# A change to a kernel

A Trainium2 kernel in raw Bass for eight cores. Each change is traced through the code before it is run; then its result is given, and at the end why.

## The inputs

From the reference program:

~~~python
kernel_name = 'mk_sandwich_d1_jaxref_1024_fbf93a'
def setup_inputs(seed: int = 0):
    np.random.seed(seed)
    _w = jnp.asarray
    def _L0_attn_setup():
        import jax, jax.numpy as jnp
        import numpy as np
        SHIFTS = (-32, -16, -4, -1, 1, 4, 16, 32)
        LN_EPS = 1e-05
        key = jax.random.key(seed)
        k_x, k_g, k_v, k_gm, k_bt = jax.random.split(key, 5)
        B, L, D = (4, 4096, 1024)
        n = len(SHIFTS) + 1
        scale = 1.0 / np.sqrt(D)
        x = jax.random.normal(k_x, (B, L, D), dtype=jnp.float32)
        gate_W = jax.random.normal(k_g, (n * D, D), dtype=jnp.float32) * scale
        value_W = jax.random.normal(k_v, (D, D), dtype=jnp.float32) * scale
        gamma = jnp.ones((D,), dtype=jnp.float32)
        beta = jnp.zeros((D,), dtype=jnp.float32)
        return {'x': x, 'gate_W': gate_W, 'value_W': value_W, 'gamma': gamma, 'beta': beta}
    _L0_attn_in = _L0_attn_setup()
    def _L0_ffn_setup():
        import jax, jax.numpy as jnp
        import numpy as np
        B, S, D_MODEL, D_HIDDEN = (4, 2048, 1024, 4096)
        def act_quant(x):
            scale = 127.0 / jnp.clip(jnp.max(jnp.abs(x), axis=-1, keepdims=True), 1e-05)
            return jnp.clip(jnp.round(x * scale), -128, 127) / scale
        def weight_quant(w):
            scale = 1.0 / jnp.clip(jnp.mean(jnp.abs(w)), 1e-05)
            return jnp.clip(jnp.round(w * scale), -1, 1) / scale
        def bit_linear(x, w):
            xq = x + jax.lax.stop_gradient(act_quant(x) - x)
            wq = w + jax.lax.stop_gradient(weight_quant(w) - w)
            return jnp.einsum('bsd,hd->bsh', xq, wq)
        def depthwise_conv1d(x_bcl, w, b):
            y = jax.lax.conv_general_dilated(x_bcl, w, window_strides=(1,), padding=[(1, 1)], dimension_numbers=('NCH', 'OIH', 'NCH'), feature_group_count=x_bcl.shape[1])
            return y + b[None, :, None]
        key = jax.random.key(seed)
        ks = jax.random.split(key, 5)
        lim1 = 1.0 / np.sqrt(D_MODEL)
        lim2 = 1.0 / np.sqrt(D_HIDDEN)
        limc = 1.0 / np.sqrt(3.0)
        return {'x': jax.random.normal(ks[0], (B, S, D_MODEL), dtype=jnp.float32), 'w1': jax.random.uniform(ks[1], (D_HIDDEN, D_MODEL), jnp.float32, -lim1, lim1), 'conv_w': jax.random.uniform(ks[2], (D_HIDDEN, 1, 3), jnp.float32, -limc, limc), 'conv_b': jax.random.uniform(ks[3], (D_HIDDEN,), jnp.float32, -limc, limc), 'w2': jax.random.uniform(ks[4], (D_MODEL, D_HIDDEN), jnp.float32, -lim2, lim2)}
    _L0_ffn_in = _L0_ffn_setup()
    _d = {
        "L0_attn_x": _L0_attn_in["x"],
        "L0_attn_gate_W": _L0_attn_in["gate_W"],
        "L0_attn_value_W": _L0_attn_in["value_W"],
        "L0_attn_gamma": _L0_attn_in["gamma"],
        "L0_attn_beta": _L0_attn_in["beta"],
        "L0_ffn_w1": _L0_ffn_in["w1"],
        "L0_ffn_conv_w": _L0_ffn_in["conv_w"],
        "L0_ffn_conv_b": _L0_ffn_in["conv_b"],
        "L0_ffn_w2": _L0_ffn_in["w2"],
    }
    _x0 = _d["L0_attn_x"]
    _d["L0_attn_x"] = jax.random.normal(jax.random.fold_in(jax.random.key(seed), 1), (4, 8192, 1024), dtype=_x0.dtype)
    del _x0
    return _d
~~~

## The kernel

This version passes the check below. Parts that the changes do not touch are left out, as marked.

~~~python
import contextlib
import numpy as np
import ml_dtypes
import concourse.bass as bass
import concourse.mybir as mybir
from concourse.bass_utils import run_bass_kernel_spmd
F32 = mybir.dt.float32
BF16 = mybir.dt.bfloat16
I16 = mybir.dt.int16
U16 = mybir.dt.uint16
F8 = mybir.dt.float8e4
ALU = mybir.AluOpType
AF = mybir.ActivationFunctionType
AX = mybir.AxisListType
B, SEQ, D = 4, 8192, 1024
DC = D // 128
H = 4096
HC = H // 128
NJ = 9
SHIFTS = [0, -32, -16, -4, -1, 1, 4, 16, 32]
LN_EPS = 1e-5
MAGIC = 1.5 * 2.0 ** 23
CT = 4096
NT = CT // 128
XR = CT + 128
HALO = NT
KR = CT + 16
V_ORDER = [HALO] + list(range(NT))
NV = len(V_ORDER)
NSTART = 10
GROUPS = [list(range(8)) + [HALO]] + [list(range(8 * g, 8 * g + 8)) for g in range(1, 4)]
V_POS = [list(range(NSTART))] + [[8 * g + 2 + i for i in range(8) if 8 * g + 2 + i < NV] for g in range(1, 4)]
NU = 10 * len(GROUPS)
STEPS = []
USTART = []
V_STEP = {}
G_STEP = {}
G_NUM = []
_q0 = 0
for _g, _tiles in enumerate(GROUPS):
    USTART.append(len(STEPS))
    for _k in V_POS[_g]:
        V_STEP[_k] = len(STEPS)
# ... lines 44 to 46 left out
        for _i, _t in enumerate(_tiles):
# ... lines 48 to 51 left out
NS = len(STEPS)
USTART.append(NS)
TP_BEFORE = {0: [0, 1, 2]}
for _k in range(3, NSTART):
    TP_BEFORE[_k - 2] = [_k]
for _g in range(1, 4):
    for _i, _k in enumerate(V_POS[_g]):
        _s = G_STEP[_g - 1, NJ - 1, _i + 2] if _i < 6 else USTART[10 * _g] + _i - 6
        TP_BEFORE.setdefault(_s, []).append(_k)
P_NUM = {}
T_NUM = {}
VR_NUM = {}
VR_USER = []
_p = 0
for _s in range(NS):
    for _k in TP_BEFORE.get(_s, ()):
        T_NUM[_k] = _p
        _p += 1
        if _k >= NSTART:
            VR_NUM["t", _k] = len(VR_USER)
            VR_USER.append(("t", _k))
    P_NUM[_s] = _p
    _p += 1
    if STEPS[_s][0] == "g":
        VR_NUM["g", _s] = len(VR_USER)
        VR_USER.append(("g", _s))
NPS = _p
P_OFF = (2 - NPS) % 4
def bank(p):
    return 2 * ((p + P_OFF) % 4)
def steps_done(s):
    return P_NUM[s - 1] + 1
def tiles_done(k):
    return T_NUM[k] + 1
NG = len(G_NUM)
NQ = NV
CHAIN_TILE = [t for tiles in GROUPS for t in tiles]
HQ = CHAIN_TILE.index(HALO)
HP, HN = 98, D // 4
CHAIN_OF = {t: q for q, t in enumerate(CHAIN_TILE)}
ADDS = []
for _s in G_NUM:
    ADDS.append((ADDS[-1] if ADDS else 0) + (1 if STEPS[_s][2] else 0))
NACC = 17
SPACE = 7
LAST = [max(n for n in range(NG) if STEPS[G_NUM[n]][5] == q) for q in range(NQ)]
CSTART = [G_STEP[STEPS[G_NUM[n]][1], NJ - 1, 0] + 2 + SPACE * STEPS[G_NUM[n]][3] for n in LAST]
CHAIN_AT = {c: q for q, c in enumerate(CSTART)}
C_SQ_A, C_D1, C_D2, C_SQ_B, C_RES, C_OUT, C_SQ, C_MAX, C_X3, C_K3, C_KOUT = 2, 4, 6, 9, 12, 14, 15, 17, 21, 23, 25
LN_AT = {}
for _g in range(1, 4):
    for _i, _k in enumerate(V_POS[_g]):
        LN_AT[USTART[10 * (_g - 1)] + (12 if _g == 1 else 6) + 8 * _i] = _k
NW = 64
NWF = 4
ABS_AT = {92 + 3 * c // 2: c for c in range(NW)}
T_TOT = max(ABS_AT) + 4
QUANT_AT = {T_TOT + 7 + 7 * c // 4: c for c in range(NW)}
T_QEND = max(QUANT_AT)
F0 = NS
PER = [384] * 10 + [256]
NP = len(PER)
PT0 = [384 * p for p in range(NP)]
NTT = [n // 128 for n in PER]
LAG = 2
W1T = HC * NP
FT = HC * (NP + LAG)
TAIL = 12
def y_done(p, tt):
    return HC * (p + LAG) + (HC * tt + HC - 1) // NTT[p]
Y_TILES = [(p, tt) for p in range(NP) for tt in range(NTT[p])]
Y_AT = {y_done(p, tt): y for y, (p, tt) in enumerate(Y_TILES)}
def build_program():
    nc = bass.Bass("TRN2", target_bir_lowering=False)
    stack = contextlib.ExitStack()
    x_d = nc.dram_tensor("x_tm", [XR, D], F32, kind="ExternalInput").ap()
    gate_d = nc.dram_tensor("gate_prep", [NJ, 128, DC, D], F32, kind="ExternalInput").ap()
    value_d = nc.dram_tensor("value_prep", [128, DC, D], F32, kind="ExternalInput").ap()
    w1_d = nc.dram_tensor("w1_prep", [HC, 128, D], F32, kind="ExternalInput").ap()
    w2_d = nc.dram_tensor("w2_prep", [HC, 128, D], F32, kind="ExternalInput").ap()
    convw_d = nc.dram_tensor("conv_prep", [128, 3 * HC], F32, kind="ExternalInput").ap()
    convb_d = nc.dram_tensor("convb_prep", [128, HC], F32, kind="ExternalInput").ap()
    gamma_d = nc.dram_tensor("gamma_prep", [128, D], F32, kind="ExternalInput").ap()
    beta_d = nc.dram_tensor("beta_prep", [128, D], F32, kind="ExternalInput").ap()
    identf_d = nc.dram_tensor("identf", [128, 128], F32, kind="ExternalInput").ap()
    identb_d = nc.dram_tensor("identb", [128, 128], BF16, kind="ExternalInput").ap()
    onesf_d = nc.dram_tensor("onesf", [128, 128], F32, kind="ExternalInput").ap()
    mask_d = nc.dram_tensor("mask", [2, 1], F32, kind="ExternalInput").ap()
    out_d = nc.dram_tensor("out_tm", [CT, D], F32, kind="ExternalOutput").ap()
    v_d = nc.dram_tensor("v_dram", [XR, D], BF16, kind="Internal").ap()
    x1_d = nc.dram_tensor("x1_dram", [NT, 128, D], BF16, kind="Internal").ap()
    vw_d = nc.dram_tensor("vw_dram", [128, DC, D], BF16, kind="Internal").ap()
    gw_d = nc.dram_tensor("gw_dram", [NJ, 128, DC, D], BF16, kind="Internal").ap()
    x2_d = nc.dram_tensor("x2_dram", [CT, D], F32, kind="Internal").ap()
    k3_d = nc.dram_tensor("k3_dram", [KR, D], BF16, kind="Internal").ap()
    m1_d = nc.dram_tensor("m1_dram", [128, HC, D // 2], BF16, kind="Internal").ap()
    m2_d = nc.dram_tensor("m2_dram", [128, HC, D // 2], BF16, kind="Internal").ap()
    top = [17408]
    def alloc(name, shape, dtype, at=None):
        off = top[0] if at is None else at
        t = nc.alloc_sbuf_tensor_at(name, shape, dtype, offset=off)
        end = off + ((int(np.prod(shape[1:])) * mybir.dt.size(dtype) + 31) & ~31)
        if at is None:
            top[0] = end
        return t, off
    identf, _ = alloc("identf_s", [128, 128], F32)
    identb, _ = alloc("identb_s", [128, 128], BF16)
    onesf, _ = alloc("onesf_s", [128, 128], F32)
    convw, _ = alloc("convw_s", [128, 3 * HC], F32)
    cw, _ = alloc("cw_s", [128, 3 * HC], F32)
    convb, _ = alloc("convb_s", [128, HC], F32)
    mask, _ = alloc("mask_s", [2, 1], F32)
    exps, _ = alloc("exps_s", [128, 12], F32)
    nhalf, half, mone, magic = (exps[:, 3 * i:3 * i + 3] for i in range(4))
    st6, _ = alloc("st6", [128, 4, 12], F32)
    mv_v, _ = alloc("mv_v", [128, NV, 2], F32)
    mv_y, _ = alloc("mv_y", [128, NT, 2], F32)
# ... lines 169 to 172 left out
    hmx, _ = alloc("hmx", [128, NP, 3], F32)
    hM, _ = alloc("hM", [128, NP, 3], F32)
    hR, _ = alloc("hR", [128, NP, 3], F32)
    hS, _ = alloc("hS", [128, NP, 3], F32)
    c2, _ = alloc("c2", [128, NP, 3], F32)
    wpart, _ = alloc("wpart", [128, NW], F32)
    wsum, _ = alloc("wsum", [128, 2], F32)
    wtot, _ = alloc("wtot", [128, 2], F32)
    wmean, _ = alloc("wmean", [128, 2], F32)
    ws, _ = alloc("ws", [128, 2], F32)
    wq2, _ = alloc("wq2", [128, 1], F32)
    gamma, _ = alloc("gamma_s", [128, D], F32)
    beta, _ = alloc("beta_s", [128, D], F32)
    wf, wf_off = alloc("wf", [128, NWF, D], F32)
    gate_t, gate_off = alloc("gate_t", [128, 2, DC, D], BF16)
    x1T, x1_off = alloc("x1T", [128, 9, DC, 128], BF16)
    wq8, _ = alloc("wq8", [128, 4, D], F8)
    xv, xv_off = alloc("xv", [128, D], F32)
    x1b, _ = alloc("x1b", [128, D], BF16)
    hx, _ = alloc("hx", [128, DC, 2], BF16)
    acc, acc_off = alloc("acc", [128, NACC, D], F32)
    acch, _ = alloc("acch", [128, HN], F32, at=top[0])
    top[0] += 2304
    vr, vr_off = alloc("vr", [128, 6, D], BF16)
    gr, _ = alloc("gr", [128, 3, D], BF16)
    pr, _ = alloc("pr", [128, 3, D], BF16)
    xt, _ = alloc("xt", [128, 2, D], F32)
    sq, _ = alloc("sq", [128, D], F32)
    kb, _ = alloc("kb", [128, 2, D], BF16)
    mfin, _ = alloc("mfin", [128, 384], BF16)
    diag, _ = alloc("diag", [128, 3, 128], F32)
    junk, _ = alloc("junk", [128, D], BF16)
    assert top[0] <= 229376, top[0]
    m1_t, _ = alloc("m1_t", [128, HC, D], F8, at=wf_off)
    m2_t, _ = alloc("m2_t", [128, HC, D], F8, at=gate_off + 16384)
# ... lines 208 to 212 left out
    yt, _ = alloc("yt", [128, 2, D], F32, at=acc_off + 14 * 4096)
    cv, _ = alloc("cv", [128, 4, 384], F32, at=xv_off)
    abt, _ = alloc("abt", [128, 4, 384], U16, at=x1_off + 8 * 2048)
    mt, _ = alloc("mt", [128, 4, 384], BF16, at=x1_off + 8 * 2048 + 3072)
    ps = nc.alloc_psum_tensor("ps", [128, 8, 512], F32)
    def semaphore(n):
        return stack.enter_context(nc.semaphore(n))
    def semaphores(n, k):
        return [semaphore(f"{n}{i}") for i in range(k)]
    s_const, s_idb, s_kpad, s_m2l, s_xv, s_x1s, s_gmb = (semaphore(n) for n in ("const", "idb", "kpad", "m2l", "xv", "x1s", "gmb"))
    s_hmv, s_hsu = (semaphore(n) for n in ("hmv", "hsu"))
    s_val, s_xld, s_vst = semaphores("val", 4), semaphores("xld", 6), semaphores("vst", 3)
    s_vld, s_gld, s_gst, s_gsw = semaphores("vld", 6), semaphores("gld", 2), semaphores("gst", 2), semaphores("gsw", 2)
    s_wld, s_wst, s_xt = semaphores("wld", NWF), semaphores("wst", 4), semaphores("xt", 2)
    s_x2st, s_kst, s_m1l, s_k3w = semaphores("x2st", NACC), semaphores("kst", 2), semaphores("m1l", 2), semaphores("k3w", 2)
    s_out = semaphores("outst", 2)
    s_mm, s_wtp, s_w1, s_mtr, s_sbc, s_wmm = (semaphore(n) for n in ("mm", "wtp", "w1", "mtr", "sbc", "wmm"))
    s_ev, s_sqa, s_sqb, s_sqr, s_x3, s_rnd, s_wab, s_wtc, s_wrnd, s_tap, s_silu, s_yev = (
        semaphore(n) for n in ("ev", "sqa", "sqb", "sqr", "x3", "rnd", "wab", "wtc", "wrnd", "tap", "silu", "yev"))
    s_x1b, s_mvv, s_hx, s_bn, s_prod, s_add, s_d1, s_d2, s_p3, s_mx, s_k3 = (
        semaphore(n) for n in ("x1b", "mvv", "hx", "bn", "prod", "add", "d1", "d2", "p3", "mx", "k3"))
    s_wsum, s_wcl, s_wq8, s_st1, s_st2, s_and, s_max, s_fold, s_hmx, s_diag, s_qi, s_qc, s_mvy, s_yad = (
        semaphore(n) for n in ("wsum", "wcl", "wq8", "st1", "st2", "and", "max", "fold", "hmx", "diag", "qi", "qc", "mvy", "yad"))
    s_ini, s_pl, s_rv, s_na, s_nb, s_nc, s_ra, s_rb, s_ab, s_wsc, s_hS, s_yab = (
        semaphore(n) for n in ("ini", "pl", "rv", "na", "nb", "nc", "ra", "rb", "ab", "wsc", "hS", "yab"))
    def v_rows(t):
        return [(16, 0, 48), (CT + 32, 48, 128)] if t == HALO else [(64 + 128 * t, 0, 128)]
    def tile_p(t):
        return 2 if t == HALO else 128
    def token_rows(ap, t, shift):
        if t == HALO:
            return ap[63 + shift:64 + CT + shift + 1:CT + 1, :]
        return ap[64 + 128 * t + shift:192 + 128 * t + shift, :]
    def x1_slot(k):
        return 8 if k == 0 else (k - 1) % 9
    def vr_free(m):
        kind, at = VR_USER[m]
        return (s_mm, tiles_done(at)) if kind == "t" else (s_prod, STEPS[at][6] + 1)
    def vld_done(m):
        return 16 * sum(2 if VR_USER[r][0] == "g" and STEPS[VR_USER[r][1]][4] == HALO else 1 for r in range(m % 6, m + 1, 6))
    def w_chunk(c):
        return w1_d[c] if c < HC else w2_d[c - HC]
    def m_chunk(c):
        return m1_d[:, c, :] if c < HC else m2_d[:, c - HC, :]
    def wld_done(c, second):
        return 16 * (c // NWF + 1 + (NW // NWF if second else 0))
    def vst_done(k):
        n = [0, 0, 0]
        for r in range(k + 1):
            n[V_STEP[r] % 3] += 32 if r == 0 else 16
        return list(enumerate(n))
    def v_needed(t, j):
        if t == HALO:
            return 1 if SHIFTS[j] > 0 else 0
        if SHIFTS[j] == 0:
            return t + 1
        return t + 1 if SHIFTS[j] < 0 or t == NT - 1 else t + 2
    def x2st_done(q):
        return 16 * len([r for r in range(q + 1) if r % NACC == q % NACC and CHAIN_TILE[r] != HALO])
    with nc.Block() as block:
        @block.sync
        def _(E):
            E.dma_start(out=identb[:], in_=identb_d).then_inc(s_idb, 16)
            for o, i in ((identf[:], identf_d), (onesf[:], onesf_d), (convw[:], convw_d),
                         (convb[:], convb_d), (mask[:], mask_d)):
                E.dma_start(out=o, in_=i).then_inc(s_const, 16)
            stored = [-1]
            def load_v(s):
                for k in TP_BEFORE.get(s, ()):
                    if k >= NSTART:
                        m = VR_NUM["t", k]
                        E.wait_ge(*vr_free(m - 6))
                        E.wait_ge(s_x1s, 16 * (k - NSTART + 1))
                        E.dma_start(out=vr[:, m % 6, :], in_=x1_d[V_ORDER[k]]).then_inc(s_vld[m % 6], 16)
                if s < NS and STEPS[s][0] == "g":
                    _, _, j, _, t, _, _ = STEPS[s]
                    m = VR_NUM["g", s]
                    if m >= 6:
                        E.wait_ge(*vr_free(m - 6))
                    k = v_needed(t, j)
                    if k > stored[0]:
                        for slot, value in vst_done(k):
                            E.wait_ge(s_vst[slot], value)
                        stored[0] = k
                    if t == HALO:
                        for r in range(2):
                            row = 63 + SHIFTS[j] + (CT + 1) * r
                            E.dma_start(out=vr[r:r + 97:32, m % 6, 0:HN],
                                        in_=v_d[row:row + 1, :].rearrange("o (g c) -> (o g) c", c=HN)).then_inc(s_vld[m % 6], 16)
                    else:
                        E.dma_start(out=vr[:, m % 6, :], in_=token_rows(v_d, t, SHIFTS[j])).then_inc(s_vld[m % 6], 16)
            for tick in range(5, F0 + FT + TAIL):
# ... lines 305 to 317 left out
                if tick == 30:
# ... lines 319 to 384 left out
        def _(E):
            made = [0]
            def step(instr):
                instr.then_inc(s_pl, 1)
                made[0] += 1
                E.wait_ge(s_pl, made[0])
            def deviation(k):
                E.wait_ge(s_mvv, k + 1)
                step(E.tensor_scalar(cols["t0"][:, k:k + 1], mv_v[:, k, 1:2], LN_EPS, None, ALU.add))
                E.tensor_tensor(cols["rv"][:, k:k + 1], cols["t0"][:, k:k + 1], nhalf[:, 0:1], ALU.pow).then_inc(s_rv, 1)
# ... lines 395 to 399 left out
            E.memset(magic, MAGIC).then_inc(s_ini, 1)
            E.wait_ge(s_ini, 1)
            for k in range(NSTART):
                deviation(k)
                if k == 4:
                    E.dma_start(out=gate_t[:, 1], in_=gate_d[0]).then_inc(s_gsw[1], 16)
            for tick in range(5, F0 + FT + TAIL):
# ... lines 407 to 417 left out
                if q is not None:
                    P = tile_p(CHAIN_TILE[q])
# ... lines 420 to 425 left out
                if q is not None:
                    P = tile_p(CHAIN_TILE[q])
# ... lines 428 to 431 left out
                if q is not None:
                    P = tile_p(CHAIN_TILE[q])
# ... lines 434 to 436 left out
                if q is not None:
                    P = tile_p(CHAIN_TILE[q])
# ... lines 439 to 443 left out
                if q is not None:
                    P = tile_p(CHAIN_TILE[q])
# ... lines 446 to 448 left out
                if q is not None:
                    P = tile_p(CHAIN_TILE[q])
# ... lines 451 to 454 left out
                if q is not None:
                    P = tile_p(CHAIN_TILE[q])
# ... lines 457 to 466 left out
                if tick == T_TOT + 1:
                    E.wait_ge(s_wtc, 1)
# ... lines 469 to 494 left out
        def _(E):
            sets = [0]
            freed = {}
            def stats(src, P):
                s = sets[0]
                if s - 4 in freed:
                    E.wait_ge(*freed[s - 4])
                E.bn_stats(st6[0:P, s % 4, 0:6], src(0))
                E.bn_stats(st6[0:P, s % 4, 6:12], src(1)).then_inc(s_bn, 1)
                sets[0] += 1
                return s
            def aggr(s, out, P, sem, count):
                E.wait_ge(s_bn, s + 1)
                E.bn_aggr(out, st6[0:P, s % 4, :]).then_inc(sem, 1)
                freed[s] = (sem, count)
            def make_x1b(k, out, x):
                E.wait_ge(s_rv, k + 1)
                E.tensor_scalar(out, x, mv_v[:, k, 0:1], cols["rv"][:, k:k + 1], ALU.subtract, ALU.mult).then_inc(s_x1b, 1)
            def start_x1b(k):
                if k >= 3:
                    E.wait_ge(s_mm, tiles_done(k - 3))
                make_x1b(k, pr[:, k % 3, :], acc[:, k % 6, :])
            for k in range(NSTART):
                E.wait_ge(s_xld[k % 6], 16 * (k // 6 + 1) + (16 if k % 6 == 0 else 0))
                s = stats(lambda h: acc[:, k % 6, 512 * h:512 * h + 512], 128)
# ... lines 520 to 522 left out
                if k == 4:
# ... lines 524 to 529 left out
            for tick in range(F0 + FT + TAIL):
                f = tick - F0
                if tick < NS and STEPS[tick][0] == "g":
                    _, _, j, _, t, q, n = STEPS[tick]
                    P = tile_p(t)
                    m = VR_NUM["g", tick]
                    E.wait_ge(s_ev, steps_done(tick + 1))
                    E.wait_ge(s_vld[m % 6], vld_done(m))
                    if t == HALO:
                        if j and n >= 3:
                            E.wait_ge(s_add, ADDS[n - 3])
                        E.tensor_tensor(pr[0:HP, n % 3, 0:HN] if j else acch[0:HP, :], gr[0:HP, tick % 3, 0:HN], vr[0:HP, m % 6, 0:HN],
                                        ALU.mult).then_inc(s_prod, 1)
                    elif j == 0:
# ... lines 544 to 546 left out
                        E.tensor_tensor(acc[0:P, q % NACC, :], gr[0:P, tick % 3, :], vr[0:P, m % 6, :], ALU.mult).then_inc(s_prod, 1)
                    else:
# ... lines 549 to 552 left out
                        E.tensor_tensor(pr[0:P, n % 3, :], gr[0:P, tick % 3, :], vr[0:P, m % 6, :], ALU.mult).then_inc(s_prod, 1)
# ... lines 554 to 558 left out
                if 1 <= tick <= NS and STEPS[tick - 1][0] == "g" and STEPS[tick - 1][2]:
                    _, _, _, _, t, q, m = STEPS[tick - 1]
                    P = tile_p(t)
# ... lines 562 to 593 left out
                if q is not None:
                    P = tile_p(CHAIN_TILE[q])
# ... lines 596 to 601 left out
                if q is not None:
                    P = tile_p(CHAIN_TILE[q])
# ... lines 604 to 608 left out
                if q is not None:
                    P = tile_p(CHAIN_TILE[q])
# ... lines 611 to 615 left out
                if q is not None:
                    P = tile_p(CHAIN_TILE[q])
# ... lines 618 to 620 left out
                if q is not None:
                    P = tile_p(CHAIN_TILE[q])
# ... lines 623 to 632 left out
                c = QUANT_AT.get(tick - 2)
                if c is not None:
                    E.wait_ge(s_wrnd, c + 1)
                    E.tensor_scalar(wf[:, c % NWF, :], wf[:, c % NWF, :], MAGIC + 1, MAGIC - 1, ALU.min, ALU.max).then_inc(s_wcl, 1)
                c = QUANT_AT.get(tick - 3)
                if c is not None:
                    E.wait_ge(s_wcl, c + 1)
                    if c >= 4:
                        E.wait_ge(s_wst[c % 4], 16 * (c // 4))
                    E.tensor_scalar(wq8[:, c % 4, :], wf[:, c % NWF, :], MAGIC, None, ALU.subtract, saturate=False).then_inc(s_wq8, 1)
# ... lines 643 to 718 left out
        def _(E):
            junked = []
            def store_v(s):
                k = STEPS[s][1]
                E.wait_ge(s_ev, steps_done(s + 1))
                for r, lo, hi in v_rows(V_ORDER[k]):
                    E.dma_start(out=v_d[r:r + hi - lo, :], in_=gr[lo:hi, s % 3, :]).then_inc(s_vst[s % 3], 16)
            def load_x(k):
                if k < NSTART:
                    s = k % 6
                    if k >= 6:
                        E.wait_ge(s_x1b, k - 5)
                    for r, lo, hi in v_rows(V_ORDER[k]):
                        E.dma_start(out=acc[lo:hi, s, :], in_=x_d[r:r + hi - lo, :]).then_inc(s_xld[s], 16)
            for k in range(4):
                load_x(k)
            E.wait_ge(s_ini, 1)
            E.activation(junk[:, 0:1], exps[:, 0:1], AF.Sigmoid)
            for tick in range(F0 + FT + TAIL):
                f = tick - F0
                if tick == T_TOT:
                    E.wait_ge(s_wtp, 1)
                    u = bank(P_NUM[tick])
                    E.copy(wtot[:], ps[:, u, 0:2]).then_inc(s_wtc, 1)
                for k in TP_BEFORE.get(tick, ()):
# ... lines 744 to 748 left out
                    load_x(k + 4)
                if tick < NS:
# ... lines 751 to 753 left out
                    if s >= 3:
                        if STEPS[s - 3][0] == "v":
                            E.wait_ge(s_vst[s % 3], vst_done(STEPS[s - 3][1])[s % 3][1])
                        else:
                            E.wait_ge(s_prod, STEPS[s - 3][6] + 1)
                    if STEPS[s][0] == "v":
                        E.activation(gr[:, s % 3, :], ps[:, u:u + 2, :], AF.Copy).then_inc(s_ev, 1)
                    else:
                        if STEPS[s][4] == HALO:
                            E.activation(gr[0:HP, s % 3, 0:HN], ps[0:HP, u, 0:HN], AF.Sigmoid).then_inc(s_ev, 1)
                        else:
                            E.activation(gr[:, s % 3, :], ps[:, u:u + 2, :], AF.Sigmoid).then_inc(s_ev, 1)
                if 1 <= tick <= NS and STEPS[tick - 1][0] == "v":
                    store_v(tick - 1)
                for u in range(10):
                    if tick == USTART[u] + 3:
# ... lines 770 to 813 left out
                c = QUANT_AT.get(tick - 5)
# ... lines 815 to 818 left out
                if q is not None:
                    P = tile_p(CHAIN_TILE[q])
# ... lines 821 to 827 left out
                if q is not None:
                    P = tile_p(CHAIN_TILE[q])
# ... lines 830 to 841 left out
                if q is not None:
                    P = tile_p(CHAIN_TILE[q])
# ... lines 844 to 849 left out
                if q is not None:
                    P = tile_p(CHAIN_TILE[q])
# ... lines 852 to 884 left out
        def _(E):
            for s in range(NS):
                for k in TP_BEFORE.get(s, ()):
# ... lines 888 to 892 left out
                    if k < NSTART:
                        E.wait_ge(s_x1b, k + 1)
                        row = pr[:, k % 3, :]
                    else:
                        m = VR_NUM["t", k]
                        E.wait_ge(s_vld[m % 6], vld_done(m))
                        row = vr[:, m % 6, :]
                    tp = ps[:, bank(p), :].bitcast(BF16)
                    for kc in range(DC):
                        mm = E.transpose(tp[:, 128 * kc:128 * kc + 128], row[:, 128 * kc:128 * kc + 128], identb[:])
                    mm.then_inc(s_mm, 1)
                u = bank(P_NUM[s])
# ... lines 905 to 912 left out
                if s == T_TOT:
                    E.wait_ge(s_const, 16 * 5)
                    E.wait_ge(s_wsum, 1)
                    E.matmul(ps[:, u, 0:2], onesf[:], wsum[:], start=True, stop=True).then_inc(s_wtp, 1)
                    E.wait_ge(s_wtc, 1)
                if STEPS[s][0] == "v":
                    k = STEPS[s][1]
                    E.wait_ge(s_ev, tiles_done(k))
# ... lines 921 to 1006 left out
        identb=np.eye(128).astype(ml_dtypes.bfloat16),
        onesf=np.ones((128, 128), dtype=np.float32))
    in_maps = []
    for core in range(8):
        b, half = core >> 1, core & 1
# ... lines 1012 to 1030 left out
        b, half = core >> 1, core & 1
# ... lines 1032 to 1034 left out
~~~

## The check

Each version is built for the chip and then run in the instruction-level simulator with its race detector on. The run must end, and the outputs must be finite and agree with the reference within bounds. A version can fail by a data race, a semaphore race, a deadlock, NaN or inf, wrong values, a read of memory that it has not written, or a refusal by the build. The simulator fills memory that was never written with NaN and refuses most reads of bytes that still belong to an earlier tile. The race detector takes semaphore waits and drains, with what follows from them, as order. Queue order serves between TensorE's matmuls and transposes, except in the row-tile case below; on another engine it does not order a compute instruction's write after an earlier compute instruction's read, whatever the distance. It also counts as data races, when nothing orders them, two engines on one PSUM bank and 32-partition quadrant, reads included; two matmuls from different row tiles of one tiling mode into one bank and quadrant; and two Pool instructions in which different Q7 cores both read or both write the same 16 partitions, the cores being counted from each operand's start partition. A wait on an engine's compute instruction covers its earlier compute instructions. Most reads of SBUF or PSUM bytes last written under another tensor's name are refused, padding included.

## Change 1, to the kernel above

~~~diff
--- before.py
+++ after.py
@@ -51,38 +51,6 @@
     _q0 += len(_tiles)
 NS = len(STEPS)
 USTART.append(NS)
-TP_BEFORE = {0: [0, 1, 2]}
-for _k in range(3, NSTART):
-    TP_BEFORE[_k - 2] = [_k]
-for _g in range(1, 4):
-    for _i, _k in enumerate(V_POS[_g]):
-        _s = G_STEP[_g - 1, NJ - 1, _i + 2] if _i < 6 else USTART[10 * _g] + _i - 6
-        TP_BEFORE.setdefault(_s, []).append(_k)
-P_NUM = {}
-T_NUM = {}
-VR_NUM = {}
-VR_USER = []
-_p = 0
-for _s in range(NS):
-    for _k in TP_BEFORE.get(_s, ()):
-        T_NUM[_k] = _p
-        _p += 1
-        if _k >= NSTART:
-            VR_NUM["t", _k] = len(VR_USER)
-            VR_USER.append(("t", _k))
-    P_NUM[_s] = _p
-    _p += 1
-    if STEPS[_s][0] == "g":
-        VR_NUM["g", _s] = len(VR_USER)
-        VR_USER.append(("g", _s))
-NPS = _p
-P_OFF = (2 - NPS) % 4
-def bank(p):
-    return 2 * ((p + P_OFF) % 4)
-def steps_done(s):
-    return P_NUM[s - 1] + 1
-def tiles_done(k):
-    return T_NUM[k] + 1
 NG = len(G_NUM)
 NQ = NV
 CHAIN_TILE = [t for tiles in GROUPS for t in tiles]
@@ -106,8 +74,37 @@
 NWF = 4
 ABS_AT = {92 + 3 * c // 2: c for c in range(NW)}
 T_TOT = max(ABS_AT) + 4
-QUANT_AT = {T_TOT + 7 + 7 * c // 4: c for c in range(NW)}
+W_STEP = T_TOT + 4
+QUANT_AT = {W_STEP + 5 + 7 * c // 4: c for c in range(NW)}
 T_QEND = max(QUANT_AT)
+TP_BEFORE = {0: [0, 1, 2]}
+for _k in range(3, NSTART):
+    TP_BEFORE[_k - 2] = [_k]
+T_NUM = {}
+P_NUM = []
+_p = 0
+for _s in range(NS):
+    for _k in TP_BEFORE.get(_s, ()):
+        T_NUM[_k] = _p
+        _p += 1
+    if _s == W_STEP:
+        W_NUM = _p
+        _p += 1
+    P_NUM.append(_p)
+    _p += 1
+NPS = _p
+def steps_done(s):
+    return P_NUM[s - 1] + 1
+def tiles_done(k):
+    return T_NUM[k] + 1
+def bank(p):
+    return 2 * ((p + 2 - NPS) % 4)
+IN_PLACE = [k for g, tiles in enumerate(GROUPS) for k in V_POS[g] if V_ORDER[k] != HALO and V_ORDER[k] in tiles]
+GR_USER = [s for s in range(NS) if STEPS[s][0] == "g" or STEPS[s][1] not in IN_PLACE]
+GR_NUM = {s: m for m, s in enumerate(GR_USER)}
+IN_PLACE_TILES = [V_ORDER[k] for k in IN_PLACE]
+VR_USER = [s for s in G_NUM if STEPS[s][2] or STEPS[s][4] not in IN_PLACE_TILES]
+VR_NUM = {s: m for m, s in enumerate(VR_USER)}
 F0 = NS
 PER = [384] * 10 + [256]
 NP = len(PER)
@@ -161,8 +158,8 @@
     cw, _ = alloc("cw_s", [128, 3 * HC], F32)
     convb, _ = alloc("convb_s", [128, HC], F32)
     mask, _ = alloc("mask_s", [2, 1], F32)
-    exps, _ = alloc("exps_s", [128, 12], F32)
-    nhalf, half, mone, magic = (exps[:, 3 * i:3 * i + 3] for i in range(4))
+    exps, _ = alloc("exps_s", [128, 15], F32)
+    nhalf, half, mone, magic, nmagic = (exps[:, 3 * i:3 * i + 3] for i in range(5))
     st6, _ = alloc("st6", [128, 4, 12], F32)
     mv_v, _ = alloc("mv_v", [128, NV, 2], F32)
     mv_y, _ = alloc("mv_y", [128, NT, 2], F32)
@@ -191,6 +188,7 @@
     x1b, _ = alloc("x1b", [128, D], BF16)
     hx, _ = alloc("hx", [128, DC, 2], BF16)
     acc, acc_off = alloc("acc", [128, NACC, D], F32)
+    accv, _ = alloc("accv", [128, NACC, 2 * D], BF16, at=acc_off)
     acch, _ = alloc("acch", [128, HN], F32, at=top[0])
     top[0] += 2304
     vr, vr_off = alloc("vr", [128, 6, D], BF16)
@@ -221,18 +219,18 @@
         return [semaphore(f"{n}{i}") for i in range(k)]
     s_const, s_idb, s_kpad, s_m2l, s_xv, s_x1s, s_gmb = (semaphore(n) for n in ("const", "idb", "kpad", "m2l", "xv", "x1s", "gmb"))
     s_hmv, s_hsu = (semaphore(n) for n in ("hmv", "hsu"))
-    s_val, s_xld, s_vst = semaphores("val", 4), semaphores("xld", 6), semaphores("vst", 3)
+    s_val, s_xld, s_x1t, s_vst = semaphores("val", 4), semaphores("xld", NSTART), semaphores("x1t", 9), semaphores("vst", 10)
     s_vld, s_gld, s_gst, s_gsw = semaphores("vld", 6), semaphores("gld", 2), semaphores("gst", 2), semaphores("gsw", 2)
     s_wld, s_wst, s_xt = semaphores("wld", NWF), semaphores("wst", 4), semaphores("xt", 2)
     s_x2st, s_kst, s_m1l, s_k3w = semaphores("x2st", NACC), semaphores("kst", 2), semaphores("m1l", 2), semaphores("k3w", 2)
     s_out = semaphores("outst", 2)
-    s_mm, s_wtp, s_w1, s_mtr, s_sbc, s_wmm = (semaphore(n) for n in ("mm", "wtp", "w1", "mtr", "sbc", "wmm"))
-    s_ev, s_sqa, s_sqb, s_sqr, s_x3, s_rnd, s_wab, s_wtc, s_wrnd, s_tap, s_silu, s_yev = (
-        semaphore(n) for n in ("ev", "sqa", "sqb", "sqr", "x3", "rnd", "wab", "wtc", "wrnd", "tap", "silu", "yev"))
+    s_mm, s_w1, s_mtr, s_sbc, s_wmm = (semaphore(n) for n in ("mm", "w1", "mtr", "sbc", "wmm"))
+    s_ev, s_sqa, s_sqb, s_sqr, s_x3, s_rnd, s_wab, s_wrnd, s_tap, s_silu, s_yev = (
+        semaphore(n) for n in ("ev", "sqa", "sqb", "sqr", "x3", "rnd", "wab", "wrnd", "tap", "silu", "yev"))
     s_x1b, s_mvv, s_hx, s_bn, s_prod, s_add, s_d1, s_d2, s_p3, s_mx, s_k3 = (
         semaphore(n) for n in ("x1b", "mvv", "hx", "bn", "prod", "add", "d1", "d2", "p3", "mx", "k3"))
-    s_wsum, s_wcl, s_wq8, s_st1, s_st2, s_and, s_max, s_fold, s_hmx, s_diag, s_qi, s_qc, s_mvy, s_yad = (
-        semaphore(n) for n in ("wsum", "wcl", "wq8", "st1", "st2", "and", "max", "fold", "hmx", "diag", "qi", "qc", "mvy", "yad"))
+    s_wsum, s_wq8, s_st1, s_st2, s_and, s_max, s_fold, s_hmx, s_diag, s_qi, s_qc, s_mvy, s_yad = (
+        semaphore(n) for n in ("wsum", "wq8", "st1", "st2", "and", "max", "fold", "hmx", "diag", "qi", "qc", "mvy", "yad"))
     s_ini, s_pl, s_rv, s_na, s_nb, s_nc, s_ra, s_rb, s_ab, s_wsc, s_hS, s_yab = (
         semaphore(n) for n in ("ini", "pl", "rv", "na", "nb", "nc", "ra", "rb", "ab", "wsc", "hS", "yab"))
     def v_rows(t):
@@ -245,11 +243,10 @@
         return ap[64 + 128 * t + shift:192 + 128 * t + shift, :]
     def x1_slot(k):
         return 8 if k == 0 else (k - 1) % 9
-    def vr_free(m):
-        kind, at = VR_USER[m]
-        return (s_mm, tiles_done(at)) if kind == "t" else (s_prod, STEPS[at][6] + 1)
+    def x1t_done(k):
+        return 16 * len([r for r in range(NSTART, k + 1) if x1_slot(r) == x1_slot(k)])
     def vld_done(m):
-        return 16 * sum(2 if VR_USER[r][0] == "g" and STEPS[VR_USER[r][1]][4] == HALO else 1 for r in range(m % 6, m + 1, 6))
+        return 16 * sum(2 if STEPS[VR_USER[r]][4] == HALO else 1 for r in range(m % 6, m + 1, 6))
     def w_chunk(c):
         return w1_d[c] if c < HC else w2_d[c - HC]
     def m_chunk(c):
@@ -257,10 +254,7 @@
     def wld_done(c, second):
         return 16 * (c // NWF + 1 + (NW // NWF if second else 0))
     def vst_done(k):
-        n = [0, 0, 0]
-        for r in range(k + 1):
-            n[V_STEP[r] % 3] += 32 if r == 0 else 16
-        return list(enumerate(n))
+        return 16 * (k // 10 + 1) + (16 if k % 10 == 0 else 0)
     def v_needed(t, j):
         if t == HALO:
             return 1 if SHIFTS[j] > 0 else 0
@@ -273,26 +267,23 @@
         @block.sync
         def _(E):
             E.dma_start(out=identb[:], in_=identb_d).then_inc(s_idb, 16)
+            for k in range(NSTART):
+                if k == 3:
+                    E.wait_ge(s_val[1], 16)
+                for r, lo, hi in v_rows(V_ORDER[k]):
+                    E.dma_start(out=acc[lo:hi, k, :], in_=x_d[r:r + hi - lo, :]).then_inc(s_xld[k], 16)
             for o, i in ((identf[:], identf_d), (onesf[:], onesf_d), (convw[:], convw_d),
                          (convb[:], convb_d), (mask[:], mask_d)):
                 E.dma_start(out=o, in_=i).then_inc(s_const, 16)
             stored = [-1]
             def load_v(s):
-                for k in TP_BEFORE.get(s, ()):
-                    if k >= NSTART:
-                        m = VR_NUM["t", k]
-                        E.wait_ge(*vr_free(m - 6))
-                        E.wait_ge(s_x1s, 16 * (k - NSTART + 1))
-                        E.dma_start(out=vr[:, m % 6, :], in_=x1_d[V_ORDER[k]]).then_inc(s_vld[m % 6], 16)
-                if s < NS and STEPS[s][0] == "g":
+                if s in VR_NUM:
                     _, _, j, _, t, _, _ = STEPS[s]
-                    m = VR_NUM["g", s]
+                    m = VR_NUM[s]
                     if m >= 6:
-                        E.wait_ge(*vr_free(m - 6))
-                    k = v_needed(t, j)
-                    if k > stored[0]:
-                        for slot, value in vst_done(k):
-                            E.wait_ge(s_vst[slot], value)
+                        E.wait_ge(s_prod, STEPS[VR_USER[m - 6]][6] + 1)
+                    for k in range(stored[0] + 1, v_needed(t, j) + 1):
+                        E.wait_ge(s_vst[k % 10], vst_done(k))
                         stored[0] = k
                     if t == HALO:
                         for r in range(2):
@@ -315,6 +306,12 @@
                     if k > NSTART:
                         E.wait_ge(s_x1b, k)
                     E.dma_start(out=xv[:], in_=token_rows(x_d, V_ORDER[k], 0)).then_inc(s_xv, 16)
+                for g in range(1, 4):
+                    for i, k in enumerate(V_POS[g]):
+                        if tick == G_STEP[g - 1, NJ - 1, i] + 2:
+                            E.wait_ge(s_mm, steps_done(G_STEP[g - 1, NJ - 1, i] + 1))
+                            E.wait_ge(s_x1s, 16 * (k - NSTART + 1))
+                            E.dma_start_transpose(out=x1T[:, x1_slot(k)], in_=x1_d[V_ORDER[k]]).then_inc(s_x1t[x1_slot(k)], 16)
                 if tick == 30:
                     E.dma_start(out=gamma[:], in_=gamma_d).then_inc(s_gmb, 16)
                     E.dma_start(out=beta[:], in_=beta_d).then_inc(s_gmb, 16)
@@ -397,11 +394,12 @@
             E.memset(nhalf, -0.5)
             E.memset(half, 0.5)
             E.memset(mone, -1.0)
+            E.memset(nmagic, -MAGIC)
             E.memset(magic, MAGIC).then_inc(s_ini, 1)
             E.wait_ge(s_ini, 1)
             for k in range(NSTART):
                 deviation(k)
-                if k == 4:
+                if k == 5:
                     E.dma_start(out=gate_t[:, 1], in_=gate_d[0]).then_inc(s_gsw[1], 16)
             for tick in range(5, F0 + FT + TAIL):
                 for u in range(2, 10):
@@ -464,8 +462,8 @@
                         E.tensor_scalar(cols["scm"][0:P, q:q + 1], cols["t5"][0:P, q:q + 1], 1.0 / 127.0, mask[0:2, 0:1], ALU.mult, ALU.mult).then_inc(s_ab, 1)
                     else:
                         E.tensor_scalar(cols["scm"][0:P, q:q + 1], cols["t5"][0:P, q:q + 1], 1.0 / 127.0, None, ALU.mult).then_inc(s_ab, 1)
-                if tick == T_TOT + 1:
-                    E.wait_ge(s_wtc, 1)
+                if tick == W_STEP + 1:
+                    E.wait_ge(s_ev, W_NUM + 1)
                     step(E.tensor_scalar(wmean[:], wtot[:], 1.0 / (H * D), 1e-5, ALU.mult, ALU.max))
                     step(E.tensor_tensor(ws[:], wmean[:], mone[:, 0:2], ALU.pow))
                     step(E.tensor_scalar(wq2[:], wmean[:, 1:2], 1.0 / 127.0, None, ALU.mult))
@@ -513,14 +511,15 @@
             def start_x1b(k):
                 if k >= 3:
                     E.wait_ge(s_mm, tiles_done(k - 3))
-                make_x1b(k, pr[:, k % 3, :], acc[:, k % 6, :])
+                make_x1b(k, pr[:, k % 3, :], acc[:, k, :])
+            E.memset(vr[0:HP, 0, 0:HN], 0.0)
             for k in range(NSTART):
-                E.wait_ge(s_xld[k % 6], 16 * (k // 6 + 1) + (16 if k % 6 == 0 else 0))
-                s = stats(lambda h: acc[:, k % 6, 512 * h:512 * h + 512], 128)
+                E.wait_ge(s_xld[k], 16 * len(v_rows(V_ORDER[k])))
+                s = stats(lambda h: acc[:, k, 512 * h:512 * h + 512], 128)
                 if k:
                     start_x1b(k - 1)
                 aggr(s, mv_v[:, k, :], 128, s_mvv, k + 1)
-                if k == 4:
+                if k == 5:
                     E.wait_ge(s_ev, tiles_done(0))
                     E.tensor_copy(hx[:], x1T[:, 8, :, 47:81:33]).then_inc(s_hx, 1)
             start_x1b(NSTART - 1)
@@ -532,25 +531,32 @@
                 if tick < NS and STEPS[tick][0] == "g":
                     _, _, j, _, t, q, n = STEPS[tick]
                     P = tile_p(t)
-                    m = VR_NUM["g", tick]
                     E.wait_ge(s_ev, steps_done(tick + 1))
-                    E.wait_ge(s_vld[m % 6], vld_done(m))
+                    g3 = GR_NUM[tick] % 3
+                    if tick in VR_NUM:
+                        m = VR_NUM[tick]
+                        E.wait_ge(s_vld[m % 6], vld_done(m))
+                        value = vr[:, m % 6, :]
+                    else:
+                        k = V_ORDER.index(t)
+                        E.wait_ge(s_vst[k % 10], vst_done(k))
+                        value = accv[:, q % NACC, D:2 * D]
                     if t == HALO:
                         if j and n >= 3:
                             E.wait_ge(s_add, ADDS[n - 3])
-                        E.tensor_tensor(pr[0:HP, n % 3, 0:HN] if j else acch[0:HP, :], gr[0:HP, tick % 3, 0:HN], vr[0:HP, m % 6, 0:HN],
+                        E.tensor_tensor(pr[0:HP, n % 3, 0:HN] if j else acch[0:HP, :], gr[0:HP, g3, 0:HN], value[0:HP, 0:HN],
                                         ALU.mult).then_inc(s_prod, 1)
                     elif j == 0:
                         if q >= NACC:
                             E.wait_ge(s_x2st[q % NACC], x2st_done(q - NACC))
                             E.wait_ge(s_k3, q - NACC + 1)
-                        E.tensor_tensor(acc[0:P, q % NACC, :], gr[0:P, tick % 3, :], vr[0:P, m % 6, :], ALU.mult).then_inc(s_prod, 1)
+                        E.tensor_tensor(acc[0:P, q % NACC, :], gr[0:P, g3, :], value[0:P, :], ALU.mult).then_inc(s_prod, 1)
                     else:
                         if n >= 3:
                             E.wait_ge(s_add, ADDS[n - 3])
                         if j == 1 and t == 0:
                             E.wait_ge(s_mm, tiles_done(NSTART - 1))
-                        E.tensor_tensor(pr[0:P, n % 3, :], gr[0:P, tick % 3, :], vr[0:P, m % 6, :], ALU.mult).then_inc(s_prod, 1)
+                        E.tensor_tensor(pr[0:P, n % 3, :], gr[0:P, g3, :], value[0:P, :], ALU.mult).then_inc(s_prod, 1)
                 if 0 <= f < W1T:
                     hc, n = f % HC, PER[f // HC]
                     E.wait_ge(s_tap, f + 1)
@@ -630,16 +636,6 @@
                     E.wait_ge(s_wab, NW)
                     E.tensor_reduce(wsum[:, 0:1], wpart[:, 0:HC], AX.X, ALU.add)
                     E.tensor_reduce(wsum[:, 1:2], wpart[:, HC:NW], AX.X, ALU.add).then_inc(s_wsum, 1)
-                c = QUANT_AT.get(tick - 2)
-                if c is not None:
-                    E.wait_ge(s_wrnd, c + 1)
-                    E.tensor_scalar(wf[:, c % NWF, :], wf[:, c % NWF, :], MAGIC + 1, MAGIC - 1, ALU.min, ALU.max).then_inc(s_wcl, 1)
-                c = QUANT_AT.get(tick - 3)
-                if c is not None:
-                    E.wait_ge(s_wcl, c + 1)
-                    if c >= 4:
-                        E.wait_ge(s_wst[c % 4], 16 * (c // 4))
-                    E.tensor_scalar(wq8[:, c % 4, :], wf[:, c % NWF, :], MAGIC, None, ALU.subtract, saturate=False).then_inc(s_wq8, 1)
                 p, r = divmod(f - 7, HC)
                 if f >= 7 and r % 4 == 0 and p < NP:
                     b, n = r // 4, PER[p]
@@ -718,55 +714,57 @@
         @block.scalar
         def _(E):
             junked = []
+            def value_rows(s):
+                k = STEPS[s][1]
+                if k in IN_PLACE:
+                    return accv[:, CHAIN_OF[V_ORDER[k]] % NACC, D:2 * D]
+                return gr[:, GR_NUM[s] % 3, :]
             def store_v(s):
                 k = STEPS[s][1]
                 E.wait_ge(s_ev, steps_done(s + 1))
                 for r, lo, hi in v_rows(V_ORDER[k]):
-                    E.dma_start(out=v_d[r:r + hi - lo, :], in_=gr[lo:hi, s % 3, :]).then_inc(s_vst[s % 3], 16)
-            def load_x(k):
-                if k < NSTART:
-                    s = k % 6
-                    if k >= 6:
-                        E.wait_ge(s_x1b, k - 5)
-                    for r, lo, hi in v_rows(V_ORDER[k]):
-                        E.dma_start(out=acc[lo:hi, s, :], in_=x_d[r:r + hi - lo, :]).then_inc(s_xld[s], 16)
-            for k in range(4):
-                load_x(k)
+                    E.dma_start(out=v_d[r:r + hi - lo, :], in_=value_rows(s)[lo:hi, :]).then_inc(s_vst[k % 10], 16)
             E.wait_ge(s_ini, 1)
-            E.activation(junk[:, 0:1], exps[:, 0:1], AF.Sigmoid)
             for tick in range(F0 + FT + TAIL):
                 f = tick - F0
-                if tick == T_TOT:
-                    E.wait_ge(s_wtp, 1)
-                    u = bank(P_NUM[tick])
-                    E.copy(wtot[:], ps[:, u, 0:2]).then_inc(s_wtc, 1)
                 for k in TP_BEFORE.get(tick, ()):
                     E.wait_ge(s_mm, tiles_done(k))
                     if k == 9:
                         E.wait_ge(s_hx, 1)
                     E.activation(x1T[:, x1_slot(k)], ps[:, bank(T_NUM[k]), :].bitcast(BF16).rearrange("p (c t) -> p c t", t=128),
                                  AF.Copy).then_inc(s_ev, 1)
-                    load_x(k + 4)
+                if tick == W_STEP:
+                    E.wait_ge(s_mm, W_NUM + 1)
+                    E.copy(wtot[:], ps[:, bank(W_NUM), 0:2]).then_inc(s_ev, 1)
                 if tick < NS:
                     s = tick
                     u = bank(P_NUM[s])
                     E.wait_ge(s_mm, steps_done(s + 1))
-                    if s >= 3:
-                        if STEPS[s - 3][0] == "v":
-                            E.wait_ge(s_vst[s % 3], vst_done(STEPS[s - 3][1])[s % 3][1])
+                    if s in GR_NUM:
+                        m = GR_NUM[s]
+                        if m >= 3:
+                            before = STEPS[GR_USER[m - 3]]
+                            if before[0] == "v":
+                                E.wait_ge(s_vst[before[1] % 10], vst_done(before[1]))
+                            else:
+                                E.wait_ge(s_prod, before[6] + 1)
+                    else:
+                        q = CHAIN_OF[V_ORDER[STEPS[s][1]]]
+                        if q >= NACC:
+                            if CHAIN_TILE[q - NACC] != HALO:
+                                E.wait_ge(s_x2st[q % NACC], x2st_done(q - NACC))
+                            E.wait_ge(s_k3, q - NACC + 1)
+                    if STEPS[s][0] == "v":
+                        E.activation(value_rows(s), ps[:, u:u + 2, :], AF.Copy).then_inc(s_ev, 1)
+                    else:
+                        if STEPS[s][4] == HALO:
+                            E.activation(gr[0:HP, GR_NUM[s] % 3, 0:HN], ps[0:HP, u, 0:HN], AF.Sigmoid).then_inc(s_ev, 1)
                         else:
-                            E.wait_ge(s_prod, STEPS[s - 3][6] + 1)
-                    if STEPS[s][0] == "v":
-                        E.activation(gr[:, s % 3, :], ps[:, u:u + 2, :], AF.Copy).then_inc(s_ev, 1)
-                    else:
-                        if STEPS[s][4] == HALO:
-                            E.activation(gr[0:HP, s % 3, 0:HN], ps[0:HP, u, 0:HN], AF.Sigmoid).then_inc(s_ev, 1)
-                        else:
-                            E.activation(gr[:, s % 3, :], ps[:, u:u + 2, :], AF.Sigmoid).then_inc(s_ev, 1)
+                            E.activation(gr[:, GR_NUM[s] % 3, :], ps[:, u:u + 2, :], AF.Sigmoid).then_inc(s_ev, 1)
                 if 1 <= tick <= NS and STEPS[tick - 1][0] == "v":
                     store_v(tick - 1)
                 for u in range(10):
-                    if tick == USTART[u] + 3:
+                    if tick == USTART[u] + (3 if u else 7):
                         if u:
                             E.wait_ge(s_gsw[u % 2], 16 * ((u + 1) // 2))
                         else:
@@ -811,7 +809,11 @@
                         E.wait_ge(s_wsc, 1)
                     E.wait_ge(s_wld[c % NWF], wld_done(c, True))
                     E.activation(wf[:, c % NWF, :], wf[:, c % NWF, :], AF.Identity, bias=magic[:, 0:1], scale=ws[:, c // HC:c // HC + 1]).then_inc(s_wrnd, 1)
-                c = QUANT_AT.get(tick - 5)
+                    if c >= 4:
+                        E.wait_ge(s_wst[c % 4], 16 * (c // 4))
+                    E.wait_ge(s_wrnd, c + 1)
+                    E.activation(wq8[:, c % 4, :], wf[:, c % NWF, :], AF.Sign, bias=nmagic[:, 0:1], saturate=False).then_inc(s_wq8, 1)
+                c = QUANT_AT.get(tick - 1)
                 if c is not None:
                     E.wait_ge(s_wq8, c + 1)
                     E.dma_start(out=m_chunk(c), in_=wq8[:, c % 4, :].bitcast(BF16)).then_inc(s_wst[c % 4], 16)
@@ -890,17 +892,16 @@
                         E.wait_ge(s_idb, 16)
                     if p >= 4:
                         E.wait_ge(s_ev, p - 3)
-                    if k < NSTART:
-                        E.wait_ge(s_x1b, k + 1)
-                        row = pr[:, k % 3, :]
-                    else:
-                        m = VR_NUM["t", k]
-                        E.wait_ge(s_vld[m % 6], vld_done(m))
-                        row = vr[:, m % 6, :]
+                    E.wait_ge(s_x1b, k + 1)
                     tp = ps[:, bank(p), :].bitcast(BF16)
                     for kc in range(DC):
-                        mm = E.transpose(tp[:, 128 * kc:128 * kc + 128], row[:, 128 * kc:128 * kc + 128], identb[:])
+                        mm = E.transpose(tp[:, 128 * kc:128 * kc + 128], pr[:, k % 3, 128 * kc:128 * kc + 128], identb[:])
                     mm.then_inc(s_mm, 1)
+                if s == W_STEP:
+                    E.wait_ge(s_ev, W_NUM - 3)
+                    E.wait_ge(s_const, 16 * 5)
+                    E.wait_ge(s_wsum, 1)
+                    E.matmul(ps[:, bank(W_NUM), 0:2], onesf[:], wsum[:], start=True, stop=True).then_inc(s_mm, 1)
                 u = bank(P_NUM[s])
                 if P_NUM[s] >= 4:
                     E.wait_ge(s_ev, P_NUM[s] - 3)
@@ -910,14 +911,12 @@
                         E.wait_ge(s_gld[unit % 2], 16 * ((unit - 10) // 2 + 1))
                     elif unit:
                         E.wait_ge(s_gsw[unit % 2], 16 * ((unit + 1) // 2))
-                if s == T_TOT:
-                    E.wait_ge(s_const, 16 * 5)
-                    E.wait_ge(s_wsum, 1)
-                    E.matmul(ps[:, u, 0:2], onesf[:], wsum[:], start=True, stop=True).then_inc(s_wtp, 1)
-                    E.wait_ge(s_wtc, 1)
                 if STEPS[s][0] == "v":
                     k = STEPS[s][1]
-                    E.wait_ge(s_ev, tiles_done(k))
+                    if k < NSTART:
+                        E.wait_ge(s_ev, tiles_done(k))
+                    else:
+                        E.wait_ge(s_x1t[x1_slot(k)], x1t_done(k))
                     for kc in range(DC):
                         if s == 0 and kc % 2 == 0:
                             E.wait_ge(s_val[kc // 2], 16)
~~~

### Trace

1. Hunks in order.
- Numbering: `TP_BEFORE` keeps only k 0–9, `W_STEP`/`W_NUM` add one PSUM event, and `P_NUM` becomes a list. `IN_PLACE`, `GR_NUM` and `VR_NUM` are new.
- `exps` has 15 columns (`nmagic`); `accv` is a BF16 view of `acc`.
- Semaphores: `xld` 10, `x1t` 9, `vst` 10; `wtp`, `wtc`, `wcl` removed.
- Sync loads x into acc slots 0–9, skips some v loads and issues `dma_start_transpose` into `x1T`.
- Pool: `nmagic` memset, k == 5, and the `W_STEP+1` wait.
- Vector: `vr` memset, in-place `value`; the clamp and subtract are removed.
- Scalar: `value_rows`, new waits, `Sign` quantisation, store at tick-1.
- PE: W matmul as its own event, `x1t` waits.

2. Event counts. Old T_TOT = 92+94+4 = 190; W_STEP = 194; the QUANT ticks run 199..309, below NS = 330. PE order in a tick is transposes, W, step; Scalar evacuates in the same order, each adding one to `s_ev`. Event p waits `s_ev >= p-3`, and W waits `W_NUM - 3`, so the four bank pairs rotate without overlap. `bank` has the old formula with the new NPS, so the last event still lands in banks 2–3. Do the removed `s_wtp`/`s_wtc` waits leave `wtot` open? Scalar waits `s_mm, W_NUM+1`, and Pool waits `s_ev, W_NUM+1` before reading it. Closed.

3. Space and semaphores. `exps` goes from 48 to 60 bytes, both padded to 64; `accv` takes an existing offset. The printed semaphores total about 141, against the 256 on the core, of which some are reserved.

4. x loads. Slot k has its own semaphore; k = 0 has two DMAs and waits 32, the others 16. Sync stops at k == 3 for `s_val[1]`; its issuer is in omitted lines, so nothing is guessed. Vector now reads `acc[:, k, :]`, one slot per tile, with no slot reuse to guard.

5. In-place set. Group 0: k 1..8 (tiles 0..7, q 0..7). Group 1: k 10..16 (tiles 9..15, q 10..16). Group 2: tiles 17..23, q 18..24. Group 3: tiles 25..31, q 26..32. Tiles 8, 16, 24 and HALO go through `gr`/`vr`.

6. Can Scalar overwrite x still being read? Step k writes accv slot k-1. Step k's matmul follows `s_ev tiles_done(k)`, hence transpose k, hence `s_x1b >= k+1`. That Vector instruction covers the earlier stats and x1b of slot k-1. Ordered. The x of slots 8 and 9 is not touched by an in-place write in group 0.

7. Slot reuse, q >= 17. For q = 18 (slot 1) Scalar waits `s_x2st[1]` and `s_k3 >= 2`, the same pair that the fp32 multiply used. Deadlock question: q = 32 needs chain 15, begun about 2+42 ticks after group 1's last unit opens and finished near tick 69 of that span. That is about 61 ticks into group 2, which has 80 steps. Chains of group 0 have the whole of group 1. No cycle.

8. The multiply reads accv bytes 2048+2i and writes acc bytes 4i..4i+3 in the same slot. The write front stays at or below the current read until i = 1023 (4092..4095 against 4094). Output is fp32, and the Trainium skill's VectorE page gives tensor_tensor no 2x_2P mode, so both streams ascend together. Names: Scalar wrote those bytes as `accv` and they are read as `accv`; the multiply then rewrites the whole slot as `acc` before the adds read it. The outgoing v store also reads these bytes; `E.wait_ge(s_vst[k % 10], vst_done(k))` precedes the overwrite.

9. `vst` values: k = 0 gives 32, k = 10 gives 48, k = 20 gives 64, k = 1 gives 16, k = 11 gives 32. Could store k+10 fill a wait for k? Every store k is awaited by an in-place multiply or a later `gr` user, and Scalar's `s_prod` waits follow before k+10 is issued. Closed.

10. `gr` slots. m = 0 is k 0, m = 1 is k 9, m = 2 the first gate step; m = 3 waits store 0, m = 4 (tick 12) waits store 9, issued at tick 10. Later users wait `s_prod` of a gate-step occupant, or the store of a v-step occupant (tiles 16 and 24). Vector indexes by `g3`, equal to Scalar's slot.

11. `vr` slots. Tiles 0..7 at j = 0 are skipped, so HALO j = 0 is m = 0, slot 0, and the multiply reads 98 partitions while its DMAs write eight rows. Unwritten bytes? `E.memset(vr[0:HP, 0, 0:HN], 0.0)` fills them. The DMA against that memset: Sync waits store 0, which depends on x1b 0 on Vector, after the memset. HALO j = 1 is m = 9, slot 3, fully loaded at m = 3. `vld_done(0)` is 32, matching two DMAs.

12. `x1T` by DMA. k = 10+i goes to slot i after group 0 tile i's last matmul (tile i has slot i). k = 18 goes to slot 8, held by tile 8; k = 19 to slot 0, held by tile 9; k = 26 to slot 7, held by tile 16. Each is the tile at index i, and Sync waits that step. `s_x1s` covers the DRAM source. PE waits `x1t_done`: k = 10 gives 16, k = 19 gives 32. Dtype is 2-byte, destination SBUF, issuer Sync, as the Trainium skill's DMA page requires. The three-dimensional output's mapping rests on the builder; the shape [128, 8, 128] has the right count.

13. Do those Sync waits stall loads? They wait for step tick-2, whose v loads lie well behind. PE for that step needs products several steps earlier. No printed loop closes.

14. Quantisation. wf = MAGIC + round(w·ws); `Sign` with bias -MAGIC gives the sign of the rounded integer, equal to clipping at ±1. `nmagic` is written before the memset carrying `s_ini`, which Scalar awaits. `Sign` waits `s_wrnd, c+1`; `wq8` reuse waits `s_wst` for c-4, issued about six ticks earlier. The store waits `s_wq8`. The wf reload guard is in omitted lines, which the diff leaves as they were.

15. Startup. Vector at k == 5 waits `tiles_done(0)`, needing only x1b 0. Scalar holds k 9 for `s_hx`, so slot 8 is not overwritten early.

16. Forecast: no fault found. The riskiest new access is Scalar's bf16 value inside a live acc slot, closed by the `s_x2st`/`s_k3` waits and the `s_vst` wait before the multiply. What remains is builder acceptance of the transpose shape and of `saturate` on an activation. A pass is expected.

Verdict before the run: it passes the check (chance of passing: 80 in 100).

### Result

The version passed the check. It also gave the right result on a Trainium2 chip.

## Why change 1 passed

A near version read memory that it had not written, or went out of bounds:

~~~text
RuntimeError: Attempt to read data for sbuf tensor vr_104 (id: 67) accessed memory that's partially uninitialized
~~~

From that version to this one:

~~~diff
--- before.py
+++ after.py
@@ -513,4 +513,5 @@
                     E.wait_ge(s_mm, tiles_done(k - 3))
                 make_x1b(k, pr[:, k % 3, :], acc[:, k, :])
+            E.memset(vr[0:HP, 0, 0:HN], 0.0)
             for k in range(NSTART):
                 E.wait_ge(s_xld[k], 16 * len(v_rows(V_ORDER[k])))
~~~

The place where the near version breaks is the first HALO multiply. `VR_USER` now leaves out the j = 0 steps of in-place tiles 0 to 7, so HALO at j = 0 becomes m = 0 in `vr` slot 0. Its two DMAs write `vr[r:r + 97:32, ...]`, eight rows in all, while the multiply reads `value[0:HP, 0:HN]`, 98 partitions. In the kernel before the change, tile 0 was m = 0 and HALO was m = 8. Slot 2 had already taken a full row load at m = 2, and that load protected the read.

`E.memset(vr[0:HP, 0, 0:HN], 0.0)` now writes exactly the rows and columns that are read. The near version differs only by this line, and its message names `vr` and partially uninitialized memory. The reading instruction is not named, but in the printed code only the Vector multiplies read `vr`, and this is the only one that reads rows which no load has yet written. The deciding rule is the check's refusal of reads of unwritten memory.

The DMAs also land after the memset. `load_v` waits `s_vst[0]` at 32. Store 0 follows step 0, whose matmul needs transpose 0. Transpose 0 waits `s_x1b`, raised by a Vector instruction issued after the memset, and the check lets such a wait cover earlier ones. HALO at j = 1 is m = 9, slot 3, already filled by m = 3. The near version on a chip: not run.

The trace in hindsight. The forecast was right. Step 11 decided it: it put HALO at m = 0 in slot 0, set 98 partitions read against eight rows written, named the memset that fills the rest, and ordered the DMAs after it. Step 16 ranked the in-place value as riskier, but the near run failed at the place step 11 had closed. One detail of step 1 is false: `VR_NUM` is not new, since the kernel before the change already had it under other keys and the change only rebuilds it; nothing in the forecast rests on that. The result settles the doubts of steps 12 and 16: the build accepts the transpose's output shape and `saturate=False` on the activation, and the data come out right. Step 4, on who raises `s_val[1]`, and step 14, on the `wf` reload guard, rested on left-out lines.

To carry over. When a change drops users from a rotating buffer, recompute which user comes first in each slot; if that user loads only some rows but reads a wider range, find the line that writes the rest before the read.
